# A change to a kernel

A Trainium2 kernel in raw Bass. Each change is traced through the code before it is run; then its result is given, and at the end why.

## The inputs

From the reference program:

~~~python
kernel_name = 'mk_gnn_preln_d2_gnn_r32_72d554'
~~~

The reference program's inputs, by name, type and shape:

~~~text
x: float32 [3125, 256]
src: int32 [53125]
dst: int32 [53125]
edge_attr_64: float32 [53125, 64]
L0_gnn_W1: float32 [64, 256]
L0_gnn_b1: float32 [256]
L0_gnn_W2: float32 [256, 256]
L0_gnn_b2: float32 [256]
L0_gnn_U1: float32 [512, 256]
L0_gnn_c1: float32 [256]
L0_gnn_U2: float32 [256, 256]
L0_gnn_c2: float32 [256]
L1_gnn_W_in: float32 [256, 256]
L1_gnn_b_in: float32 [256]
L1_gnn_W_out: float32 [256, 256]
L1_gnn_b_out: float32 [256]
~~~

## The kernel

This version passes the check below. Parts that the changes do not touch are left out, as marked.

~~~python
import concourse.bass as bass
from concourse import mybir
from contextlib import ExitStack
FP32 = mybir.dt.float32
FP16 = mybir.dt.float16
BF16 = mybir.dt.bfloat16
FP8 = mybir.dt.float8e4
I32 = mybir.dt.int32
U32 = mybir.dt.uint32
ALU = mybir.AluOpType
ACT = mybir.ActivationFunctionType
AX = mybir.AxisListType
N_NODES = 3125
N_EDGES = 53125
D = 256
R = 64
P = 125
NT = N_NODES // P
EC = N_EDGES // P
NSTEPS = 6
EPS = 1e-5
WIN = 128
GW = 1
# ... lines 24 to 42 left out
BATCH = 4
NB = (PATCHES + BATCH - 1) // BATCH
RING = 3
LAG = 33
SL = 5
# ... lines 48 to 54 left out
CH = 5
NCHUNK = NT // CH
LOW = 2048.0
WIDE = 112
PARTS = ((0, WIDE), (WIDE, P))
LAND = 16 * len(PARTS)
def move(eng, to, of, landed):
    for a, b in PARTS:
        eng.dma_start(to[a:b], of[a:b]).then_inc(landed, 16)
class Link:
    def __init__(self, eng, sem):
        self.eng, self.sem, self.n = eng, sem, 0
    def __call__(self, ins):
        self.n += 1
        ins.then_inc(self.sem, 1)
        self.eng.wait_ge(self.sem, self.n)
# ... lines 71 to 90 left out
def prepare(nc, t, x, src, dst, attr, in_order, h_dram, ids_dram, W1, b1, W2, b2):
    with ExitStack() as ctx:
        sb = lambda n, s, d: ctx.enter_context(nc.sbuf_tensor(n, s, d))
        sem = lambda n: ctx.enter_context(nc.semaphore(n))
# ... lines 95 to 101 left out
        after = sb("after", [CHK, (N_EDGES - 1) // CHK], I32)
# ... lines 103 to 120 left out
        made, chain, var_ready, std_ready, norm_ready, h_ready, h_out = (
            sem(n) for n in ("made", "prep_chain", "var_ready", "std_ready", "norm_ready", "h_ready", "h_out"))
        ids_copied, w_in, starts_set, rows_at, raw_floats, raw_turned = (
# ... lines 124 to 134 left out
        block = ctx.enter_context(nc.Block())
        @block.sync
        def _(sp):
            sp.dma_start(t.dst_i[:, :], dst.rearrange("(p c) -> p c", p=P)).then_inc(ids_in, 16)
            sp.dma_start(here[:, :], dst[0:N_EDGES - 1].rearrange("(p c) -> p c", p=CHK)).then_inc(next_in, 16)
            sp.dma_start(after[:, :], dst[1:N_EDGES].rearrange("(p c) -> p c", p=CHK)).then_inc(next_in, 16)
            x_v = x.rearrange("(n p) d -> p n d", p=P)
            for c in range(CHUNKS):
                move(sp, xs[:, c * XC:(c + 1) * XC, :], x_v[:, c * XC:(c + 1) * XC, :], x_in[c])
            h_v = h_dram.rearrange("(n p) d -> p n d", p=P)
            for c in range(CHUNKS):
                sp.wait_ge(h_ready, c + 1)
                move(sp, h_v[:, c * XC:(c + 1) * XC, :], hs[:, c * XC:(c + 1) * XC, :], h_out)
            sp.wait_ge(h_out, LAND * CHUNKS)
            sp.wait_ge(ids_copied, 32)
            sort_sync(sp)
        @block.gpsimd
        def _(pool):
# ... lines 153 to 177 left out
        def _(pe):
            pe.wait_ge(made, 13)
            for b in range(NT):
                pe.wait_ge(hot_made, b + 2)
                last = nc.tensor.matmul(ps_hot[0:NT, 0:EC], pick[:, NT - 1 - b:2 * NT - 1 - b], hot[:, b, :],
                                        start=(b == 0), stop=(b == NT - 1))
            last.then_inc(histogram, 1)
            pe.wait_ge(groups_ready, 1)
            nc.tensor.matmul(ps[:, 0:1], t.before[0:NT, :], groups, start=True, stop=True).then_inc(ends_set, 1)
            pe.wait_ge(passed_ready, 1)
            for c in range(IDC):
                last = nc.tensor.matmul(ps_start[0:IDW, c:c + 1], passed[0:NT - 1, 1, c * IDW:(c + 1) * IDW], t.ones[0:NT - 1, 0:1],
                                        start=True, stop=True)
            last.then_inc(starts_set, 1)
            for k in range(2):
                last = nc.tensor.matmul(ps_row[:, k, 0:NG], t.ones[0:NT - 1, :], passed[0:NT - 1, k, :], start=True, stop=True)
            pe.wait_ge(falls_ready, 1)
            nc.tensor.matmul(ps_row[:, 1, NG:NG + 1], t.ones[0:CHK, :], falls[:, :], start=True, stop=True).then_inc(rows_set, 1)
            turn_ids(nc, pe, t, raw_f, ps_ids, raw_floats, raw_turned)
            sort_tensor(pe)
        @block.scalar
        def _(act):
            for odd in range(2):
                act.dma_start(t.w1[odd * R:(odd + 1) * R, :], W1).then_inc(w_in, 16)
            act.dma_start(t.w2[:, :, :], W2.rearrange("(m p) n -> p m n", p=128)).then_inc(w_in, 16)
            act.dma_start(t.b1c[:, :], b1.rearrange("(m p) -> p m", p=128), allow_slow_non_contiguous=True).then_inc(w_in, 16)
            act.dma_start(t.b2_all[:, :], b2.partition_broadcast(128)).then_inc(w_in, 16)
            for k, a in enumerate((src, dst)):
                act.dma_start(ids_dram[k].rearrange("(o n) -> o n", o=1), a.rearrange("(o n) -> o n", o=1)).then_inc(ids_copied, 16)
            for c in range(CHUNKS):
                at = slice(c * XC, (c + 1) * XC)
                act.wait_ge(var_ready, c + 1)
                nc.scalar.activation(rstd[:, at], nmr[:, at], ACT.Sqrt).then_inc(std_ready, 1)
                act.wait_ge(norm_ready, c + 1)
                for n in range(c * XC, (c + 1) * XC):
                    last = nc.scalar.activation(hs[:, n, :], xs[:, n, :], ACT.Relu, bias=nmr[:, n:n + 1],
                                                scale=rstd[:, n:n + 1])
                last.then_inc(h_ready, 1)
                if c == 2:
                    act.wait_ge(rows_set, 1)
                    nc.scalar.copy(t.group_bucket[:, :], ps_row[:, 0, 0:NG]).then_inc(bucket_set, 1)
                    nc.scalar.copy(t.group_bucket_i[:, :], ps_row[:, 0, 0:NG])
            act.wait_ge(w_in, 5 * 16)
        @block.vector
        def _(dve):
# ... lines 223 to 285 left out
def edge_sort(nc, t, ctx, src, attr, in_order, ids_dram, order_known, raw, raw_f, ps_ids, raw_in, raw_floats, raw_turned):
    sb = lambda n, s, d: ctx.enter_context(nc.sbuf_tensor(n, s, d))
    sem = lambda n: ctx.enter_context(nc.semaphore(n))
# ... lines 289 to 303 left out
    ids_in, chain, filled, passed, counted, totals, all_scattered, ids_copied = (
# ... lines 305 to 310 left out
    def sync(sp):
# ... lines 312 to 316 left out
        with sp.If(sp.value_load(t.unsorted[0:1, 0:1], min_val=0, max_val=N_EDGES) > 0):
# ... lines 318 to 325 left out
            for k in range(2):
                sp.dma_start(ids_dram[k].rearrange("(o n) -> o n", o=1), in_order[k].rearrange("(o n) -> o n", o=1)).then_inc(ids_copied, 16)
            sp.wait_ge(ids_copied, 32)
    def gpsimd(pool):
        pool.memset(t.gate_cell[:, :], 0.0).then_inc(passed, 1)
        def scatter(q, turn):
# ... lines 332 to 334 left out
            for s in range(SLOT):
                at = slot_pos[:, q, s:s + 1].bitcast(U32)
                for to, what in zip(in_order, (slot_src[:, q, s:s + 1], slot_dst[:, q, s:s + 1], attrs[:, q, s, :])):
                    to = to if len(to.shape) == 2 else to.rearrange("(n o) -> n o", o=1)
# ... lines 339 to 341 left out
        with pool.If(pool.value_load(t.unsorted[0:1, 0:1], min_val=0, max_val=N_EDGES) > 0):
# ... lines 343 to 348 left out
            pool.sem_inc(all_scattered, 1)
            gather_ids(pool, t, raw, in_order[0:2], raw_in)
    def tensor(pe):
        pe.wait_ge(order_known, 1)
        with pe.If(pe.value_load(t.unsorted[0:1, 0:1], min_val=0, max_val=N_EDGES) > 0):
            pe.wait_ge(counted, 1)
            nc.tensor.matmul(ps[:, 0:NPATCH], t.before[0:P, :], cnt[:, :], start=True, stop=True)
            nc.tensor.matmul(ps[:, 128:128 + NPATCH], t.ones[0:P, :], cnt[:, :], start=True, stop=True).then_inc(totals, 1)
            turn_ids(nc, pe, t, raw_f, ps_ids, raw_floats, raw_turned, 1)
    def vector(dve):
        v = nc.vector
        def fill(c, q, turn, landed):
# ... lines 361 to 363 left out
            v.tensor_copy(slot_src[:, q, :], src_i[:, bass.ds(c * SLOT, SLOT)]).then_inc(chain, 1)
            v.tensor_copy(slot_dst[:, q, :], t.dst_i[:, bass.ds(c * SLOT, SLOT)]).then_inc(chain, 1)
            v.tensor_copy(slot_pos[:, q, :], pos_i[:, bass.ds(c * SLOT, SLOT)]).then_inc(filled, 1)
        dve.wait_ge(order_known, 1)
        with dve.If(dve.value_load(t.unsorted[0:1, 0:1], min_val=0, max_val=N_EDGES) > 0):
# ... lines 369 to 375 left out
            with dve.Fori(0, NPATCH) as b:
                v.tensor_scalar(hot[:, :], patch[:, :], t.cols[0:P, bass.ds(b, 1)], None, ALU.is_equal).then_inc(chain, 1)
                dve.wait_ge(chain, b * 2 + (n1 + 1))
                v.tensor_reduce(cnt[:, bass.ds(b, 1)], hot[:, :], AX.X, ALU.add).then_inc(chain, 1)
                dve.wait_ge(chain, b * 2 + (n1 + 2))
            link.n = n1 + 2 * NPATCH
            dve.sem_inc(counted, 1)
# ... lines 383 to 388 left out
            with dve.Fori(0, NPATCH) as b:
                v.tensor_scalar(hot[:, :], patch[:, :], t.cols[0:P, bass.ds(b, 1)], None, ALU.is_equal).then_inc(chain, 1)
                dve.wait_ge(chain, b * 4 + (n2 + 1))
                v.tensor_tensor_scan(rank[:, :], hot[:, :], zeros[:, :], base[:, bass.ds(b, 1)], ALU.add, ALU.add).then_inc(chain, 1)
                dve.wait_ge(chain, b * 4 + (n2 + 2))
                v.tensor_tensor(hot[:, :], hot[:, :], rank[:, :], ALU.mult).then_inc(chain, 1)
                dve.wait_ge(chain, b * 4 + (n2 + 3))
                v.tensor_tensor(pos[:, :], pos[:, :], hot[:, :], ALU.add).then_inc(chain, 1)
                dve.wait_ge(chain, b * 4 + (n2 + 4))
# ... lines 398 to 406 left out
            dve.wait_ge(chain, link.n + 2 * NCH)
# ... lines 408 to 412 left out
        self.n, self.half, self.slot = slots * k + c, (slots // ring) * k + c // ring, c % ring
        self.deep, self.round = c % slots, k + c // slots
def need(eng, sem, value):
    if not isinstance(value, int) or value > 0:
        eng.wait_ge(sem, value)
# ... lines 418 to 430 left out
def split_row(nc, link, t, parts, row, work):
    v = nc.vector
    hi, rest = work[:, 0, :], work[:, 1, :]
    acc = work[:, 2, :]
    link(v.tensor_copy(parts[:, :], row[:, :]))
    link(v.tensor_copy(hi, parts[:, :]))
    link(v.tensor_scalar(acc, hi, t.ident[0:3, 0:1], None, ALU.mult))
    link(v.tensor_tensor(rest, row[:, :], hi, ALU.subtract))
    link(v.tensor_copy(parts[:, :], rest))
    link(v.tensor_copy(hi, parts[:, :]))
    link(v.scalar_tensor_tensor(out=acc, in0=hi, scalar=t.ident[0:3, 1:2], in1=acc, op0=ALU.mult, op1=ALU.add))
    link(v.tensor_tensor(rest, rest, hi, ALU.subtract))
    link(v.scalar_tensor_tensor(out=acc, in0=rest, scalar=t.ident[0:3, 2:3], in1=acc, op0=ALU.mult, op1=ALU.add))
    link(v.tensor_copy(parts[:, :], acc))
def edge_messages(nc, t, h_dram, attr, attr_in_order, U1, c1, U2, c2, Win, bin_):
    with ExitStack() as ctx:
        sb = lambda n, s, d: ctx.enter_context(nc.sbuf_tensor(n, s, d))
        pb = lambda n, s: ctx.enter_context(nc.psum_tensor(n, s, FP32))
        sem = lambda n: ctx.enter_context(nc.semaphore(n))
        w1, w2, b1c = t.w1, t.w2, t.b1c
        at = sb("attr_tile", [128, 2, NW, R], FP32)
# ... lines 452 to 459 left out
        psT = pb("psT", [128, 512])
# ... lines 461 to 465 left out
        (chain, opened, turned, copied, up_done, hid_ready, half_done, gate_done, seeded, gate_ready,
         msg_ready, high_ready, low_ready, hot_ready, sum_done, sum_added) = (sem("m_" + n) for n in names)
        rec_in = [sem("rec_in0"), sem("rec_in1")]
        hg_in = [sem(f"hg_in{q}") for q in range(DEEP)]
        DEPTH = 4
        LOADS = NW * 16
        block = ctx.enter_context(nc.Block())
        @block.sync
        def _(sp):
            def loads(attr):
                def step(back):
# ... lines 477 to 480 left out
                    for j in range(NW):
                        row = sp.value_load(t.group_row[0:1, bass.ds(g.n * NW + j, 1)], min_val=0, max_val=N_EDGES - GRP)
                        sp.dma_start(at[:, g.slot, j, :], attr[bass.ds(row, WIN), :]).then_inc(rec_in[g.slot], 16)
# ... lines 484 to 491 left out
            sp.dma_start(t.c2_all[:, :], c2.partition_broadcast(128)).then_inc(t.w_node, 16)
            sp.dma_start(t.wi[:, :, :], Win.rearrange("(m p) n -> p m n", p=128)).then_inc(t.w_node, 16)
            sp.dma_start(t.bir[:, :], bin_.partition_broadcast(3)).then_inc(t.w_node, 16)
            sp.dma_start(t.bi_all[:, :], bin_.partition_broadcast(128)).then_inc(t.w_node, 16)
        @block.gpsimd
        def _(pool):
            for n in range(TURNS):
                if n >= DEEP:
                    pool.wait_ge(msg_ready, n - DEEP + 1)
                for j in range(n * NW, (n + 1) * NW):
                    pool.indirect_dma_start(
                        out=hg[:, n % DEEP, j % NW, :], out_offset=None, in_=h_dram[:, :],
                        in_offset=bass.IndirectOffsetOnAxis(ap=t.src_of[:, j:j + 1].bitcast(U32), axis=0)
                    ).then_inc(hg_in[n % DEEP], 16)
        @block.tensor
        def _(pe):
# ... lines 508 to 525 left out
            def step(back):
                g = back(0)
                if g is not None:
                    pe.wait_ge(rec_in[g.slot], g.half * LOADS + LOADS)
# ... lines 530 to 533 left out
                    last.then_inc(turned, 1)
# ... lines 535 to 540 left out
                if g is not None:
                    pe.wait_ge(copied, g.n + 1)
# ... lines 543 to 560 left out
        def _(act):
# ... lines 562 to 568 left out
            def step(back):
                g = back(0)
                if g is not None:
                    act.wait_ge(turned, g.n + 1)
                    need(act, up_done, g.n - 1)
                    nc.scalar.copy(rT[:, g.slot, :], psT[:, 0:2 * WIN]).then_inc(copied, 1)
                g = back(3)
                if g is not None:
                    act.wait_ge(msg_ready, g.n + 1)
                    need(act, sum_done, (g.n - 1) * NW)
                    nc.scalar.mul(msg_hi[:, g.slot, :, 0:D], msg[:, :, :], MSG_SCALE / 2).then_inc(high_ready, 1)
# ... lines 580 to 587 left out
                if g is not None:
                    need(act, msg_ready, g.n)
                    for half, done in enumerate((half_done, gate_done)):
                        at = slice(2 * half, 2 * half + 2)
                        act.wait_ge(done, g.n + 1)
                        nc.scalar.activation(gate[:, at, :], psG[:, at, :], ACT.Tanh, scale=0.5).then_inc(gate_ready, 1)
# ... lines 594 to 597 left out
        def _(dve):
# ... lines 599 to 608 left out
            def step(back):
                g4 = back(4)
                if g4 is not None:
                    _, buckets = nc.values_load_multi_w_load_instructions(
# ... lines 613 to 617 left out
                if g is not None:
                    dve.wait_ge(high_ready, g.n + 1)
                    v.scalar_tensor_tensor(out=msg_lo[:, g.slot, :, :], in0=msg[:, :, :], scalar=MSG_SCALE / 2,
                                           in1=msg_hi[:, g.slot, :, 0:D], op0=ALU.mult, op1=ALU.subtract).then_inc(low_ready, 1)
# ... lines 622 to 640 left out
def node_stage(nc, t, y_dram, ids_dram):
    with ExitStack() as ctx:
        sb = lambda n, s, d: ctx.enter_context(nc.sbuf_tensor(n, s, d))
        pb = lambda n, s: ctx.enter_context(nc.psum_tensor(n, s, FP32))
        sem = lambda n: ctx.enter_context(nc.semaphore(n))
# ... lines 646 to 674 left out
        psT = pb("psT1", [128, 2, 512])
# ... lines 676 to 683 left out
        (chain, scaled_u, turned_, copied, up_done, hid_ready, down_done, base_set, base_ready, x1_ready,
         var_ready, std_ready, norm_ready, h2_ready, turned2, copied2, in_done, act_ready, acc_ready,
         high_ready, rest_ready, low_ready, stored) = (sem("n_" + n) for n in names)
        names = ["made", "split_ready", "summed", "starts_ready", "rows_set", "rows_ready", "raw_in", "raw_floats", "raw_turned",
                 "raw_placed", "squared", "norms", "norm_set", "b_split"]
        (made, split_ready, summed, starts_ready, rows_set, rows_ready, raw_in, raw_floats, raw_turned,
         raw_placed, squared, norms, norm_set, b_split) = (sem("q_" + n) for n in names)
# ... lines 691 to 700 left out
        block = ctx.enter_context(nc.Block())
        @block.sync
        def _(sp):
            for p in range(NP):
                sp.wait_ge(acc_ready, p + 1)
                move(sp, y_v[:, tiles(p), :], t.acc[:, tiles(p), :], stored)
            sp.wait_ge(stored, LAND * NP)
        @block.gpsimd
        def _(pool):
# ... lines 710 to 713 left out
            for s in range(STEPS):
                if s < NP:
                    pool.tensor_tensor(t.x1[:, tiles(s), :], t.x1[:, tiles(s), :], t.h[:, tiles(s), :], ALU.add).then_inc(base_set, 1)
# ... lines 717 to 727 left out
                if p >= 0:
                    pool.wait_ge(rest_ready, p + 1)
                    pool.tensor_scalar(t.term[0][:, tiles(p), D:2 * D], rest[:, 0:len(PAIRS[p]), :], LOW, None, ALU.mult).then_inc(low_ready, 1)
        @block.tensor
        def _(pe):
            pe.wait_ge(t.w_node, 16 * NODE_LOADS)
            for s in range(STEPS):
                if s < NP:
                    for n in PAIRS[s]:
                        if n > 1:
                            pe.wait_ge(copied, n - 1)
                        for m in range(4):
                            of = t.h[:, n, m * 128:(m + 1) * 128] if m < 2 else t.sums[:, n, (m - 2) * 128:(m - 1) * 128]
                            last = nc.tensor.transpose(psT[:, n % 2, m * P:(m + 1) * P], of, t.ident[0:P, 0:P])
                        last.then_inc(turned_, 1)
# ... lines 743 to 753 left out
                if 0 <= p < NP:
                    if p == 0:
                        pe.wait_ge(scaled_u, 1)
                    pe.wait_ge(copied, PAIRS[p][-1] + 1)
# ... lines 758 to 780 left out
                if 0 <= p < NP:
                    pe.wait_ge(hid_ready, p + 1)
                    if p > 0:
                        pe.wait_ge(x1_ready, p)
# ... lines 785 to 798 left out
                if 0 <= p < NP:
                    if p == 0:
                        pe.wait_ge(b_split, 1)
# ... lines 802 to 810 left out
        def _(act):
            act.wait_ge(t.w_node, 16 * NODE_LOADS)
            for s in range(STEPS):
                p = s - OUT
                if p >= 0:
                    act.wait_ge(in_done, p + 1)
                    if p > 0:
                        act.wait_ge(acc_ready, p)
                    nc.scalar.activation(sg[:, 0:len(PAIRS[p]), :], psY[0:P, 0:len(PAIRS[p]), :], ACT.Silu).then_inc(act_ready, 1)
                if s < NP:
                    for i, n in enumerate(PAIRS[s]):
                        act.wait_ge(turned_, n + 1)
                        if s > 1 and i == 0:
                            act.wait_ge(up_done, s - 1)
                        nc.scalar.copy(catT[:, s % 2, :, i * P:(i + 1) * P],
                                       psT[:, n % 2, 0:4 * P].rearrange("p (m c) -> p m c", m=4)).then_inc(copied, 1)
# ... lines 827 to 847 left out
                if p >= 0:
                    act.wait_ge(acc_ready, p + 1)
                    nc.scalar.copy(t.term[0][:, tiles(p), 0:D], t.acc[:, tiles(p), :]).then_inc(high_ready, 1)
        @block.vector
        def _(dve):
# ... lines 853 to 860 left out
            v.tensor_tensor(split.rearrange("p (b q) -> p b q", q=PPT), deg[:, :].rearrange("p (b o) -> p b o", o=1).to_broadcast([P, NT, PPT]),
                            in_patch[:, :].rearrange("p (o q) -> p o q", o=1).to_broadcast([P, NT, PPT]), ALU.mult).then_inc(split_ready, 1)
# ... lines 863 to 866 left out
            dve.sem_inc(b_split, 1)
# ... lines 868 to 914 left out
            for s in range(STEPS):
                p = s - OUT
                if p >= 0:
                    at, n = tiles(p), len(PAIRS[p])
                    dve.wait_ge(act_ready, p + 1)
                    v.tensor_scalar(t.acc[:, at, :], sg[:, 0:n, :], t.scale[0:P, 0:1], None, ALU.mult).then_inc(acc_ready, 1)
                p = s - DOWN
                if 0 <= p < NP:
# ... lines 923 to 925 left out
                    v.tensor_tensor(t.x1[:, at, :], t.x1[:, at, :], psV[0:P, 0:len(PAIRS[p]), :], ALU.add).then_inc(x1_ready, 1)
                    dve.wait_ge(x1_ready, p + 1)
# ... lines 928 to 961 left out
                if p >= 0:
                    at, n = tiles(p), len(PAIRS[p])
                    dve.wait_ge(high_ready, p + 1)
                    if p > 0:
# ... lines 966 to 972 stand in the diff
        term, acc = t.term, t.acc
        low = sb("low_sum", [P, SL, D], FP32)
        rest = low
        val = sb("val", [P, SL, D], FP32)
        cols_rep = sb("cols_rep", [128, 128, BATCH], FP16)
        hot_part = sb("hot_part", [128, RING, 128, BATCH], FP16)
        hot_key = sb("hot_key", [128, RING, 128, BATCH], FP16)
        pieces = [[(b, max(q * BATCH, b * PPT), min((q + 1) * BATCH, (b + 1) * PPT))
                   for b in range(q * BATCH // PPT, (min((q + 1) * BATCH, PATCHES) - 1) // PPT + 1)] for q in range(NB)]
        piece_at = [sum(len(p) for p in pieces[:q]) for q in range(NB + 1)]
        filled = sb("counts_filled", [P, piece_at[NB]], FP32)
# ... lines 984 to 989 stand in the diff
         made, hot_ready, window_done, taken, full_set, full_all, crowd_set, chain) = (sem("f_" + n) for n in names)
        one = lambda a: a.rearrange("p (o d) -> p o d", o=1)
        batch_of = lambda w: w // BATCH
# ... lines 993 to 999 stand in the diff
                with eng.Fori(1, NT // SL) as k:
                    for n in range(SL):
                        do(i, Turn(k, n, SL), at)
        @block.gpsimd
        def _(pool):
            pool.iota(cols_rep[:, :, :], pattern=[[1, 128], [0, BATCH]], base=0, channel_multiplier=0,
                      allow_small_or_imprecise_dtypes=True).then_inc(made, 1)
            pool.memset(t.counts[:, :, N_NODES:CW], 0.0).then_inc(made, 1)
# ... lines 1008 to 1013 stand in the diff
                pe_at = t.counts[0:P, b, k * P:k * P + 128]
                return nc.tensor.matmul(ps[b % SL][:, 0:2 * D], pe_at, term[n][:, k, :], start=(k == 0), stop=(k == NT - 1))
            pe.wait_ge(made, 3)
            for w in range(PATCHES + LAG):
                if w < PATCHES:
# ... lines 1019 to 1023 left out
                    last = nc.tensor.matmul(ps_count[q % 2][:, j * KEYS5:(j + 1) * KEYS5], hot_part[:, q % RING, :, j],
# ... lines 1025 to 1027 left out
                if w >= LAG:
                    b, k = divmod(w - LAG, NT)
                    if k == 0:
                        pe.wait_ge(taken, batch_of(b * PPT + PPT - 1) + 1)
                        if b >= SL:
                            pe.wait_ge(val_ready, b - SL + 1)
# ... lines 1034 to 1036 left out
            def step(odd, at):
                for n in range(NT):
                    pe.wait_ge(val_ready, at + (n - SL + 1))
                    for k in range(NT):
                        if n == 0:
# ... lines 1042 to 1049 stand in the diff
                act.wait_ge(window_done, q + 1)
                for s, (b, w0, w1) in enumerate(pieces[q]):
                    bucket = t.counts[0:P, b, 0:N_NODES].rearrange("p (k c l) -> p k c l", k=NT, l=Q5)
                    j0, n = w0 - q * BATCH, w1 - w0
                    last = nc.scalar.activation(
                        bucket[:, :, w0 - b * PPT:w1 - b * PPT, :],
                        ps_count[q % 2][0:P, j0 * KEYS5:(j0 + n) * KEYS5].rearrange("p (j k l) -> p k j l", k=NT, l=Q5), ACT.Copy,
                        accum_out=filled[:, piece_at[q] + s:piece_at[q] + s + 1], saturate=False)
                last.then_inc(taken, 1)
            def lower(i, tile, q, n):
                act.wait_ge(product, n + 1)
                need(act, val_ready, n - SL + 1)
                nc.scalar.activation(low[:, q, :], ps[q][0:P, D:2 * D], ACT.Copy,
                                     scale=t.inv_deg[:, 1, i, tile]).then_inc(low_ready, 1)
            def upper(i, tile, q, n):
                act.wait_ge(val_ready, n + 1)
                nc.scalar.copy(term[(i + 1) % 2][:, tile, 0:D], one(val[:, q, :])).then_inc(high_ready, 1)
            def remainder(i, tile, q, n):
                act.wait_ge(rest_ready, n + 1)
                nc.scalar.mul(term[(i + 1) % 2][:, tile, D:2 * D], one(rest[:, q, :]), LOW).then_inc(term_ready, 1)
            last_at = done_at(NT - 1)
            for q in range(last_at + 7):
                if q < NB:
                    take(q)
                for b in range(NT):
                    for after, do in ((1, lower), (3, upper), (6, remainder)):
                        if q == done_at(b) + after:
                            do(0, slice(b, b + 1), b % SL, b)
# ... lines 1078 to 1087 stand in the diff
            link = Link(dve, chain)
            def hot(q):
                if q >= RING:
                    dve.wait_ge(window_done, q - RING + 1)
                for to, of in ((hot_part, t.patch_part), (hot_key, t.patch_key)):
                    n = 128 if to is hot_part else KEYS5
                    last = v.tensor_tensor(to[:, q % RING, 0:n, :], cols_rep[:, 0:n, :],
                                           of[:, q * BATCH:(q + 1) * BATCH].rearrange("p (o j) -> p o j", o=1).to_broadcast([128, n, BATCH]),
                                           ALU.is_equal)
                last.then_inc(hot_ready, 1)
            def value(i, tile, q, n):
                dve.wait_ge(low_ready, n + 1)
                need(dve, acc_ready, n - SL + 1)
                v.scalar_tensor_tensor(out=val[:, q, :], in0=ps[q][0:P, 0:D], scalar=t.inv_deg[:, 0, i, tile],
                                       in1=low[:, q, :], op0=ALU.mult, op1=ALU.add).then_inc(val_ready, 1)
            def residue(i, tile, q, n):
                if i < NSTEPS - 1:
                    dve.wait_ge(high_ready, n + 1)
                    v.tensor_tensor(rest[:, q, :], val[:, q, :], term[(i + 1) % 2][:, tile, 0:D].rearrange("p o d -> p (o d)"),
                                    ALU.subtract).then_inc(rest_ready, 1)
                else:
                    dve.wait_ge(val_ready, n + 1)
                a = acc[:, tile, :]
                v.tensor_tensor(a, a, one(val[:, q, :]), ALU.add).then_inc(acc_ready, 1)
            dve.wait_ge(made, 3)
            last_at = done_at(NT - 1)
            for q in range(last_at + RING + 3):
# ... lines 1115 to 1119 left out
                for b in range(NT):
                    for after, do in ((RING, value), (RING + 2, residue)):
                        if q == done_at(b) + after:
                            do(0, slice(b, b + 1), b % SL, b)
# ... lines 1124 to 1128 left out
            link(v.tensor_tensor(fullest[:, 2:3], fullest[:, 2:3], fullest[:, 3:4], ALU.max))
            link(v.tensor_scalar(t.crowded[:, :], fullest[:, 2:3], 0.0, None, ALU.is_gt))
            def do(i, g, at):
                tile = bass.ds(g.n, 1)
# ... lines 1133 to 1140 stand in the diff
        acc = t.acc
        total = sb("total", [P, NT, D], FP32)
        rows = sb("rows", [128, 2, GW, D], FP32)
        idx = sb("row_idx", [128, 2, GW], I32)
# ... lines 1145 to 1150 stand in the diff
        next_in = [sem("e_next_in0"), sem("e_next_in1")]
        tiled = lambda a: a.rearrange("(n p) d -> p n d", p=P)
        block = ctx.enter_context(nc.Block())
        crowded = lambda eng: eng.If(eng.value_load(t.crowded[0:1, 0:1], min_val=0, max_val=1) > 0)
        @block.sync
        def _(sp):
            with crowded(sp):
                sp.dma_start(acc[:, :, :], tiled(y_dram)).then_inc(acc_in, 16)
                for i in range(NSTEPS):
                    def step(back):
                        g = back(0)
                        if g is None:
                            return
                        n = g.n + i * NG
                        need(sp, ids_ready, n - 1)
                        row = sp.value_load(t.group_row[0:1, bass.ds(g.n, 1)], min_val=0, max_val=N_EDGES - GRP)
                        sp.dma_start(idx_next[:, g.slot, :], ids_dram[0][bass.ds(row, GRP)].rearrange("(p j) -> p j", j=GW)
                                     ).then_inc(next_in[g.slot], 16)
                    pipeline(sp, NG, 0, step)
# ... lines 1170 to 1175 stand in the diff
                pool.memset(t.gate_cell[:, :], 0.0).then_inc(passed, 1)
                for i in range(NSTEPS):
                    def step(back):
                        g = back(0)
                        if g is None:
                            return
                        n = g.n + i * NG
                        need(pool, product, n - 1)
                        pool.wait_ge(ids_ready, n + 1)
                        if i > 0 and isinstance(g.n, int):
                            pool.wait_ge(stored, 16 * i)
                        pool.wait_ge(passed, n + 1)
                        pool.tensor_tensor(t.gate_cell[:, 1:2], t.gate_cell[:, 0:1], t.gate_cell[:, 0:1], ALU.add).then_inc(passed, 1)
                        for j in range(GW):
                            pool.indirect_dma_start(
                                out=rows[:, g.slot, j, :], out_offset=None, in_=(term_dram if i else y_dram)[:, :],
                                in_offset=bass.IndirectOffsetOnAxis(ap=idx[:, g.slot, j:j + 1].bitcast(U32), axis=0)
                            ).then_inc(rows_in[g.slot], 16)
                    pipeline(pool, NG, 0, step)
        landed = lambda i, g: (g.half + i * (NG // 2)) * (16 * GW)
        @block.tensor
        def _(pe):
            with crowded(pe):
                for i in range(NSTEPS):
                    def step(back):
                        g = back(0)
                        if g is None:
                            return
                        n = g.n + i * NG
                        pe.wait_ge(rows_in[g.slot], landed(i, g) + 16 * GW)
                        pe.wait_ge(hot_ready, n + 1)
                        need(pe, added, n - 1 + (i + 1) if not isinstance(n, int) or n > 1 else 0)
                        for j in range(GW):
                            last = nc.tensor.matmul(ps[g.slot][0:P, 0:D], hot[:, g.slot, j, :], rows[:, g.slot, j, :],
# ... lines 1210 to 1215 stand in the diff
            with crowded(dve):
                for i in range(NSTEPS):
                    if i > 0:
                        dve.wait_ge(stored, 16 * i)
                    v.memset(total[:, :, :], 0.0).then_inc(added, 1)
                    def step(back):
                        g = back(0)
                        if g is not None:
                            n = g.n + i * NG
                            need(dve, rows_in[g.slot], landed(i, g))
                            dve.wait_ge(next_in[g.slot], (g.half + i * (NG // 2)) * 16 + 16)
                            v.tensor_copy(idx[:, g.slot, :], idx_next[:, g.slot, :]).then_inc(ids_ready, 1)
                            need(dve, product, n - 1)
                            v.tensor_tensor(hot[:, g.slot, :, :], t.cols[:, 0:P].rearrange("p (o c) -> p o c", o=1).to_broadcast([128, GW, P]),
                                            t.local_of[:, bass.ds(g.n * GW, GW)].rearrange("p (j o) -> p j o", o=1).to_broadcast([128, GW, P]),
                                            ALU.is_equal).then_inc(hot_ready, 1)
                        g = back(1)
                        if g is not None:
# ... lines 1234 to 1238 left out
                            v.tensor_tensor(at_b, at_b, ps[g.slot][0:P, 0:D].rearrange("p (o d) -> p o d", o=1), ALU.add).then_inc(added, 1)
                    pipeline(dve, NG, 1, step)
                    dve.wait_ge(added, (i + 1) * (NG + 1))
                    v.tensor_tensor(total[:, :, :], total[:, :, :],
                                    t.inv_deg[:, 0, i, :].rearrange("p (n o) -> p n o", o=1).to_broadcast([P, NT, D]),
                                    ALU.mult).then_inc(term_ready, 1)
                    dve.wait_ge(term_ready, i + 1)
                    if i == 0:
                        dve.wait_ge(acc_in, 16)
                    else:
# ... lines 1249 to 1254 stand in the diff
                                   src[:, u // 2, (u % 2) * 128:(u % 2 + 1) * 128], ident[0:P, 0:P])
    return last
def turned(psT, out):
# ... lines 1258 to 1338 stand in the diff
    dram = lambda n, s: nc.dram_tensor(n, s, FP32).ap()
    h_dram = dram("h_nodes", [N_NODES, D])
    in_order = (nc.dram_tensor("src_in_order", [N_EDGES], I32).ap(), nc.dram_tensor("dst_in_order", [N_EDGES], I32).ap(),
                dram("attr_in_order", [N_EDGES, R]))
    ids_dram = [nc.dram_tensor(n, [N_EDGES], I32).ap() for n in ("edge_src", "edge_dst")]
    y_dram = dram("y_nodes", [N_NODES, D])
    term_dram = dram("gathered_term", [N_NODES, D])
    t = Tables()
    with ExitStack() as ctx:
        keep = lambda scope: (lambda n, s, d: scope.enter_context(nc.sbuf_tensor(n, s, d)))
        sb = keep(ctx)
        t.ident = sb("ident", [128, 128], FP32)
        t.ones_h = sb("ones_h", [128, 128], BF16)
# ... lines 1352 to 1355 left out
        t.scale = sb("scale", [128, 2], FP32)
        t.inv_deg = sb("inv_deg", [P, 2, NSTEPS, NT], FP32)
        t.crowded = sb("crowded", [128, 1], I32)
# ... lines 1359 to 1361 left out
        t.x1 = sb("x1", [P, NT, D], FP32)
        t.acc = sb("acc", [P, NT, D], FP32)
        t.term = [sb("term0", [P, NT, 2 * D], FP16)]
        t.group_row = sb("group_row", [128, NG], I32)
        t.local_of = sb("local_of", [128, NG * GW], FP32)
        t.chunk_in = [ctx.enter_context(nc.semaphore(f"chunk_in{c}")) for c in range(NCHUNK)]
        with ExitStack() as nodes:
            sb = keep(nodes)
            t.before = sb("before", [128, 128], FP32)
            t.ones = sb("ones", [128, 128], FP32)
# ... lines 1372 to 1390 left out
            t.w_node = nodes.enter_context(nc.semaphore("w_node"))
            t.h = sb("h", [P, NT, D], FP32)
            with ExitStack() as edges:
                sb = keep(edges)
                t.dst_i = sb("dst_i", [P, EC], I32)
                t.dst_f = sb("dst_f", [P, EC], FP32)
                t.cols_i = sb("cols_i", [128, COLS], I32)
                t.cols_all = sb("cols_all", [128, COLS], FP32)
# ... lines 1399 to 1410 stand in the diff
    import numpy as _np
    import concourse.bacc as _bacc
    from concourse import mybir as _mybir
# ... lines 1414 to 1427 left out
~~~

## The check

Each version is built for the chip and then run in the instruction-level simulator with its race detector on. The run must end, and the outputs must be finite and agree with the reference within bounds. A version can fail by a data race, a semaphore race, a deadlock, NaN or inf, wrong values, a read of memory that it has not written, or a refusal by the build. The simulator fills memory that was never written with NaN and refuses most reads of bytes that still belong to an earlier tile.

## Change 1, to the kernel above

~~~diff
--- before.py
+++ after.py
@@ -966,7 +966,7 @@
                         dve.wait_ge(low_ready, p)
                     v.tensor_tensor(rest[:, 0:n, :], t.acc[:, at, :], t.term[0][:, at, 0:D], ALU.subtract).then_inc(rest_ready, 1)
             dve.wait_ge(low_ready, NP)
-def diffusion(nc, t):
+def diffusion(nc, t, Wout, bout, out):
     with ExitStack() as ctx:
         sb = lambda n, s, d: ctx.enter_context(nc.sbuf_tensor(n, s, d))
         sem = lambda n: ctx.enter_context(nc.semaphore(n))
@@ -984,6 +984,15 @@
         fullest = sb("fullest", [128, 4], FP32)
         ps = [ctx.enter_context(nc.psum_tensor(f"ps_term{i}", [128, 512], FP32)) for i in range(SL)]
         ps_count = [ctx.enter_context(nc.psum_tensor(f"ps_count{i}", [128, 512], FP32)) for i in range(2)]
+        result = term[0].bitcast(FP32)
+        bo_all = sb("bo_all", [128, D], FP32)
+        dT = hot_part[:, :, :, :].rearrange("p r c j -> p (r c j)")[:, 0:8 * P].bitcast(FP32).rearrange("p (s m c) -> p s m c", s=2, m=2)
+        w_out, x1_ready, turned3, copied3, out_done, result_ready, stored = (
+            sem("r_" + n) for n in ("w_out", "x1_ready", "turned", "copied", "out_done", "result_ready", "stored"))
+        psD = ps_count[0][:, :].rearrange("p (s m c) -> p s m c", s=2, m=2)
+        psO = ps_count[1][:, :].rearrange("p (s d) -> p s d", s=2)
+        LAST = (NSTEPS - 1) * NT
+        PARCELS = ((0, 5), (5, 10), (10, 15), (15, 20), (20, 24), (24, NT))
         names = ["product", "low_ready", "val_ready", "high_ready", "rest_ready", "term_ready", "acc_ready",
                  "made", "hot_ready", "window_done", "taken", "full_set", "full_all", "crowd_set", "chain"]
         (product, low_ready, val_ready, high_ready, rest_ready, term_ready, acc_ready,
@@ -993,7 +1002,7 @@
         done_at = lambda b: batch_of(b * NT + NT - 1 + LAG)
         block = ctx.enter_context(nc.Block())
         def later(eng, do):
-            for i in range(1, NSTEPS):
+            for i in range(1, NSTEPS - 1):
                 at = i * NT
                 for n in range(SL):
                     do(i, Turn(0, n, SL), at)
@@ -1008,6 +1017,17 @@
             pool.memset(fullest[:, :], 0.0).then_inc(made, 1)
             pool.wait_ge(full_set, 1)
             pool.partition_all_reduce(fullest[:, 1:2], fullest[:, 0:1], 128, bass.bass_isa.ReduceOp.max).then_inc(full_all, 1)
+            pool.wait_ge(w_out, 32)
+            pool.tensor_tensor(t.x1[:, :, :], t.x1[:, :, :], bo_all[0:P, :].rearrange("p (o d) -> p o d", o=1).to_broadcast([P, NT, D]),
+                               ALU.add).then_inc(x1_ready, 1)
+        @block.sync
+        def _(sp):
+            sp.dma_start(t.wo[:, :, :], Wout.rearrange("(m p) n -> p m n", p=128)).then_inc(w_out, 16)
+            sp.dma_start(bo_all[:, :], bout.partition_broadcast(128)).then_inc(w_out, 16)
+            for a, b in PARCELS:
+                sp.wait_ge(result_ready, b)
+                move(sp, out.rearrange("(n p) d -> p n d", p=P)[:, a:b, :], result[:, a:b, :], stored)
+            sp.wait_ge(stored, LAND * len(PARCELS))
         @block.tensor
         def _(pe):
             def spread(n, b, k):
@@ -1042,8 +1062,32 @@
                             pe.wait_ge(term_ready, at + (k + 1 - NT))
                         last = spread(odd, n, k)
                     last.then_inc(product, 1)
+                    if at == LAST:
+                        turn_out(n - 1)
+                        multiply_out(n - 2)
+            def turn_out(n):
+                if n >= 0:
+                    pe.wait_ge(acc_ready, LAST + n + 1)
+                    if n > 1:
+                        pe.wait_ge(copied3, n - 1)
+                    for m in range(2):
+                        last = nc.tensor.transpose(psD[:, n % 2, m, 0:P], acc[:, n, m * 128:(m + 1) * 128], t.ident[0:P, 0:P])
+                    last.then_inc(turned3, 1)
+            def multiply_out(n):
+                if n >= 0:
+                    if n == 0:
+                        pe.wait_ge(w_out, 32)
+                    pe.wait_ge(copied3, n + 1)
+                    if n > 1:
+                        pe.wait_ge(result_ready, n - 1)
+                    for m in range(2):
+                        last = nc.tensor.matmul(psO[0:P, n % 2, :], dT[:, n % 2, m, :], t.wo[:, m, :], start=(m == 0), stop=(m == 1))
+                    last.then_inc(out_done, 1)
             for i in range(1, NSTEPS):
                 step(i % 2, i * NT)
+            turn_out(NT - 1)
+            multiply_out(NT - 2)
+            multiply_out(NT - 1)
         @block.scalar
         def _(act):
             def take(q):
@@ -1078,10 +1122,17 @@
             def do(i, g, at):
                 tile = bass.ds(g.n, 1)
                 lower(i, tile, g.slot, g.n + at)
-                if i < NSTEPS - 1:
-                    upper(i, tile, g.slot, g.n + at)
-                    remainder(i, tile, g.slot, g.n + at)
+                upper(i, tile, g.slot, g.n + at)
+                remainder(i, tile, g.slot, g.n + at)
             later(act, do)
+            for n in range(NT + 1):
+                if n < NT:
+                    lower(NSTEPS - 1, slice(n, n + 1), n % SL, LAST + n)
+                if n > 0:
+                    act.wait_ge(turned3, n)
+                    if n > 2:
+                        act.wait_ge(out_done, n - 2)
+                    nc.scalar.activation(dT[:, (n - 1) % 2, :, :], psD[:, (n - 1) % 2, :, 0:P], ACT.Copy, scale=t.scale[:, 1:2]).then_inc(copied3, 1)
         @block.vector
         def _(dve):
             v = nc.vector
@@ -1133,8 +1184,17 @@
                 value(i, tile, g.slot, g.n + at)
                 residue(i, tile, g.slot, g.n + at)
             later(dve, do)
-            dve.wait_ge(acc_ready, NSTEPS * NT)
-def gathered_diffusion(nc, t, y_dram, term_dram, ids_dram):
+            for n in range(NT + 2):
+                if n < NT:
+                    value(NSTEPS - 1, slice(n, n + 1), n % SL, LAST + n)
+                    residue(NSTEPS - 1, slice(n, n + 1), n % SL, LAST + n)
+                if n == 2:
+                    dve.wait_ge(x1_ready, 1)
+                    dve.wait_ge(term_ready, LAST)
+                if n > 1:
+                    dve.wait_ge(out_done, n - 1)
+                    v.tensor_tensor(result[:, n - 2, :], t.x1[:, n - 2, :], psO[0:P, (n - 2) % 2, :], ALU.add).then_inc(result_ready, 1)
+def gathered_diffusion(nc, t, y_dram, term_dram, ids_dram, out):
     with ExitStack() as ctx:
         sb = lambda n, s, d: ctx.enter_context(nc.sbuf_tensor(n, s, d))
         sem = lambda n: ctx.enter_context(nc.semaphore(n))
@@ -1145,6 +1205,14 @@
         idx_next = sb("row_idx_next", [128, 2, GW], I32)
         hot = sb("hot_row", [128, 2, GW, P], FP32)
         ps = [ctx.enter_context(nc.psum_tensor(f"ps_gather{i}", [128, 512], FP32)) for i in range(2)]
+        acc_c = t.acc[:, :, :].rearrange("p (c n) d -> p c n d", n=CH)
+        x1_c = t.x1[:, :, :].rearrange("p (c n) d -> p c n d", n=CH)
+        dT = sb("dT_all", [128, 2, 2 * CH * P], FP32)
+        psT = ctx.enter_context(nc.psum_tensor("psT3", [128, 3, 512], FP32))
+        psO = ctx.enter_context(nc.psum_tensor("psO", [128, 3, 512], FP32))
+        out_c = lambda c: out.rearrange("(c n p) d -> c p n d", n=CH, p=P)[c]
+        turned_, copied, out_done, res_ready, out_stored = (
+            sem("o_" + n) for n in ("turned", "copied", "out_done", "res_ready", "stored"))
         names = ["chain", "acc_in", "ids_ready", "hot_ready", "product", "added", "term_ready", "stored", "passed"]
         chain, acc_in, ids_ready, hot_ready, product, added, term_ready, stored, passed = (sem("e_" + n) for n in names)
         rows_in = [sem("rows_in0"), sem("rows_in1")]
@@ -1170,6 +1238,10 @@
                     sp.wait_ge(term_ready, i + 1)
                     sp.dma_start(tiled(term_dram), total[:, :, :]).then_inc(stored, 16)
                 sp.wait_ge(stored, 16 * NSTEPS)
+                for c in range(NCHUNK):
+                    sp.wait_ge(res_ready, c + 1)
+                    move(sp, out_c(c), x1_c[:, c, :, :], out_stored)
+                sp.wait_ge(out_stored, LAND * NCHUNK)
         @block.gpsimd
         def _(pool):
             with crowded(pool):
@@ -1210,6 +1282,27 @@
                                                     start=(j == 0), stop=(j == GW - 1))
                         last.then_inc(product, 1)
                     pipeline(pe, NG, 0, step)
+                pe.wait_ge(chain, NSTEPS)
+                for c in range(NCHUNK + 1):
+                    if c < NCHUNK:
+                        if c > 0:
+                            pe.wait_ge(copied, c)
+                        turn_chunk(nc, psT, acc_c[:, c, :, :], t.ident).then_inc(turned_, 1)
+                    if c > 0:
+                        pe.wait_ge(copied, c)
+                        if c > 1:
+                            pe.wait_ge(res_ready, c - 1)
+                        multiply_chunk(nc, psO, dT[:, (c - 1) % 2, :], t.wo).then_inc(out_done, 1)
+        @block.scalar
+        def _(act):
+            with crowded(act):
+                for c in range(NCHUNK):
+                    act.wait_ge(turned_, c + 1)
+                    if c > 1:
+                        act.wait_ge(out_done, c - 1)
+                    for of, to in turned(psT, dT[:, c % 2, :]):
+                        last = nc.scalar.activation(to, of, ACT.Copy, scale=t.scale[:, 1:2])
+                    last.then_inc(copied, 1)
         @block.vector
         def _(dve):
             v = nc.vector
@@ -1249,6 +1342,11 @@
                         dve.wait_ge(chain, i)
                     v.tensor_tensor(acc[:, :, :], acc[:, :, :], total[:, :, :], ALU.add).then_inc(chain, 1)
                     dve.wait_ge(chain, i + 1)
+                for c in range(NCHUNK):
+                    dve.wait_ge(out_done, c + 1)
+                    for of, to in products(psO, x1_c[:, c, :, :]):
+                        last = v.tensor_tensor(to, to, of, ALU.add)
+                    last.then_inc(res_ready, 1)
 def turn_chunk(nc, psT, src, ident):
     for u in range(2 * CH):
         last = nc.tensor.transpose(psT[:, u // 4, (u % 4) * P:(u % 4 + 1) * P],
@@ -1258,81 +1356,17 @@
     full = 2 * CH // 4
     return [(psT[:, 0:full, 0:4 * P], out[:, 0:full * 4 * P].rearrange("p (b c) -> p b c", b=full)),
             (psT[:, full, 0:(2 * CH - 4 * full) * P], out[:, full * 4 * P:2 * CH * P])]
-def multiply_chunk(nc, psO, xT, w, ones, bias_parts):
+def multiply_chunk(nc, psO, xT, w):
     for n in range(CH):
         to = psO[0:P, n // 2, (n % 2) * D:(n % 2 + 1) * D]
         for m in range(2):
             u = 2 * n + m
-            nc.tensor.matmul(to, xT[:, u * P:(u + 1) * P], w[:, m, :], start=(m == 0), stop=False)
-        last = nc.tensor.matmul(to, ones[0:3, 0:P], bias_parts[:, :], start=False, stop=True)
+            last = nc.tensor.matmul(to, xT[:, u * P:(u + 1) * P], w[:, m, :], start=(m == 0), stop=(m == 1))
     return last
 def products(psO, tiles):
     even = CH // 2
     return [(psO[0:P, 0:even, :].rearrange("p b (h d) -> p (b h) d", h=2), tiles[:, 0:2 * even, :]),
             (psO[0:P, even:even + 1, 0:D], tiles[:, 2 * even:CH, :])]
-def node_output(nc, t, Wout, bout, out):
-    with ExitStack() as ctx:
-        sb = lambda n, s, d: ctx.enter_context(nc.sbuf_tensor(n, s, d))
-        pb = lambda n, s: ctx.enter_context(nc.psum_tensor(n, s, FP32))
-        sem = lambda n: ctx.enter_context(nc.semaphore(n))
-        wo = sb("wo", [128, 2, D], FP32)
-        bor = sb("bor", [3, D], FP32)
-        bow = sb("bow", [3, 3, D], FP32)
-        bop = sb("bop", [3, D], BF16)
-        acc = t.acc[:, :, :].rearrange("p (c n) d -> p c n d", n=CH)
-        x1 = t.x1[:, :, :].rearrange("p (c n) d -> p c n d", n=CH)
-        dT = sb("dT", [128, 2, 2 * CH * P], FP32)
-        psT = pb("psT3", [128, 3, 512])
-        psO = pb("psO", [128, 3, 512])
-        names = ["w_in", "b_split", "chain", "turned", "copied", "out_done", "res_ready"]
-        w_in, b_split, chain, turned_, copied, out_done, res_ready = (sem("o_" + n) for n in names)
-        stored = sem("out_stored")
-        block = ctx.enter_context(nc.Block())
-        rows = lambda a, c: a.rearrange("(c n p) d -> c p n d", n=CH, p=P)[c]
-        @block.sync
-        def _(sp):
-            sp.dma_start(wo[:, :, :], Wout.rearrange("(m p) n -> p m n", p=128)).then_inc(w_in, 16)
-            for c in range(NCHUNK):
-                sp.wait_ge(res_ready, c + 1)
-                move(sp, rows(out, c), x1[:, c, :, :], stored)
-            sp.wait_ge(stored, LAND * NCHUNK)
-        @block.tensor
-        def _(pe):
-            for c in range(NCHUNK + 1):
-                if c < NCHUNK:
-                    if c > 0:
-                        pe.wait_ge(copied, c)
-                    turn_chunk(nc, psT, acc[:, c, :, :], t.ident).then_inc(turned_, 1)
-                if c > 0:
-                    if c == 1:
-                        pe.wait_ge(w_in, 4 * 16)
-                        pe.wait_ge(b_split, 1)
-                    pe.wait_ge(copied, c)
-                    if c > 1:
-                        pe.wait_ge(res_ready, c - 1)
-                    multiply_chunk(nc, psO, dT[:, (c - 1) % 2, :], wo, t.ones_h, bop).then_inc(out_done, 1)
-        @block.scalar
-        def _(act):
-            for r in range(3):
-                act.dma_start(bor[r:r + 1, :], bout.rearrange("(o n) -> o n", o=1)).then_inc(w_in, 16)
-            for c in range(NCHUNK):
-                act.wait_ge(turned_, c + 1)
-                if c > 1:
-                    act.wait_ge(out_done, c - 1)
-                for of, to in turned(psT, dT[:, c % 2, :]):
-                    last = nc.scalar.activation(to, of, ACT.Copy, scale=t.scale[:, 1:2])
-                last.then_inc(copied, 1)
-        @block.vector
-        def _(dve):
-            link = Link(dve, chain)
-            dve.wait_ge(w_in, 4 * 16)
-            split_row(nc, link, t, bop, bor, bow)
-            dve.sem_inc(b_split, 1)
-            for c in range(NCHUNK):
-                dve.wait_ge(out_done, c + 1)
-                for of, to in products(psO, x1[:, c, :, :]):
-                    last = nc.vector.tensor_tensor(to, to, of, ALU.add)
-                last.then_inc(res_ready, 1)
 class Tables:
     pass
 def gnn_kernel(nc, x, src, dst, attr, W1, b1, W2, b2, U1, c1, U2, c2, Win, bin_, Wout, bout, out):
@@ -1399,12 +1433,12 @@
                 prepare(nc, t, x, src, dst, attr, in_order, h_dram, ids_dram, W1, b1, W2, b2)
             edge_messages(nc, t, h_dram, attr, in_order[2], U1, c1, U2, c2, Win, bin_)
             node_stage(nc, t, y_dram, ids_dram)
+        t.wo = keep(ctx)("wo", [128, 2, D], FP32)
         with ExitStack() as graph:
             t.counts = graph.enter_context(nc.sbuf_tensor("counts", [128, NT, CW], FP8))
             t.term.append(graph.enter_context(nc.sbuf_tensor("term1", [P, NT, 2 * D], FP16)))
-            diffusion(nc, t)
-        gathered_diffusion(nc, t, y_dram, term_dram, ids_dram)
-        node_output(nc, t, Wout, bout, out)
+            diffusion(nc, t, Wout, bout, out)
+        gathered_diffusion(nc, t, y_dram, term_dram, ids_dram, out)
 _INS = ["x", "src", "dst", "edge_attr_64", "L0_gnn_W1", "L0_gnn_b1", "L0_gnn_W2", "L0_gnn_b2", "L0_gnn_U1", "L0_gnn_c1",
         "L0_gnn_U2", "L0_gnn_c2", "L1_gnn_W_in", "L1_gnn_b_in", "L1_gnn_W_out", "L1_gnn_b_out"]
 def kernel(**inputs):
~~~

### Trace

1. The diff, in order.
- `diffusion` gains `Wout, bout, out`.
- New names are `result` (FP32 view of `term[0]`), `bo_all`, `dT` (view of `hot_part`), seven semaphores, `psD` (view of `ps_count[0]`), `psO` (view of `ps_count[1]`), `LAST = 125` and `PARCELS`.
- `later` runs i = 1..4 only.
- Pool adds the bias to `t.x1`. A sync block loads `t.wo` and `bo_all` and stores parcels.
- PE gains `turn_out` and `multiply_out` in the last step. ACT and DVE get an unrolled last step.
- `gathered_diffusion` gains transposes, products and stores for the crowded case.
- `multiply_chunk` loses its bias matmul, and `node_output` goes.
- `t.wo` is allocated after the node scope closes.

2. Is the last step numerically complete? Step i reads `term[i % 2]` and `upper` writes `term[(i + 1) % 2]`. Step 5 reads `term[1]`, which is filled at i = 4. `later` covers i = 1..4, and i = 0 stands apart. `term_ready` reaches 5*25 = 125 = `LAST`. For n = 0, PE waits for `at + (k + 1 - NT)` = 101..125, so the counts agree.

3. May `result` overwrite `term[0]`? Its last readers are the matmuls of step 4 and `residue` at i = 3. Its last writers are `upper` and `remainder` at i = 3. DVE's first result write comes after `value(5, n=2)`, which waited on `low_ready` 128. That follows `product` 128, a matmul after all of step 4 on PE, where matmuls complete in order. `dve.wait_ge(term_ready, LAST)` covers ACT's writes. The view has 512 fp16 = 256 fp32 per tile, so its shape is [P, NT, D]. This reuse is ordered.

4. `dT` in `hot_part`: `8 * P` = 1000 fp16 = 500 fp32 = 2*2*125, inside 1536 fp16. PE read `hot_part` for the counts long before any `turned3`, and ACT writes only after `turned3`. Slot reuse is closed by `if n > 2: act.wait_ge(out_done, n - 2)`: the copy of tile 2 (n = 3) waits for 1, which is tile 0 multiplied.

5. Bias: Pool waits for `w_out` 32, the whole sum of the two loads, so an intermediate count cannot pass. DVE waits for `x1_ready` before reading `x1`. In the crowded case `x1` already holds the bias once, `result` lives elsewhere, and `multiply_chunk` adds no bias, so the second `out` is also right. The first output stores finish at `sp.wait_ge(stored, LAND * len(PARCELS))`, before the second ones.

6. Can the last step deadlock? At n = 0, PE spreads tile 0 and both helpers return. At n = 1 it spreads, then `turn_out(0)` waits for `acc_ready` 126, which DVE makes at its n = 0. At n = 2, `turn_out(1)` waits for 127, then `multiply_out(0)` waits for `copied3` 1, which ACT makes at its n = 1 after `turned3` 1. DVE at n = 2 waits for `out_done` 1.
In a middle trip, n = 12, `turn_out(11)` waits for `acc_ready` 137 and `copied3` 10. `multiply_out(10)` waits for `copied3` 11 and `result_ready` 9, which DVE makes at its n = 10. At the tail, `multiply_out(24)` waits for `copied3` 25 and `result_ready` 23. The latter is tile 22, stored by DVE at n = 24 on `out_done` 23. No cycle appears.

7. PSUM slots: do two `psD` slots share a bank? `ps_count[0]` is [128, 512] FP32, one 2 KiB bank. The split `(s m c)` with s = 2, m = 2 gives c = 128, so slot 0 is columns 0..255 and slot 1 is 256..511 of that same bank. `psO` likewise places slots 0 and 1 at columns 0..255 and 256..511 of `ps_count[1]`'s bank.

8. What orders PE's write of one slot against the reader of the other? `turn_out(n)` has `pe.wait_ge(copied3, n - 1)`, which covers copies of tiles 0..n-2. The copy of tile n-1 is not covered. `acc_ready` for tile n needs `lower(n)`, and ACT issues `lower(n)` before the copy of tile n-1 in the same trip, so that chain does not imply it. With n = 10, PE writes columns 0..255 while ACT may still read tile 9 in columns 256..511, over the same quadrants. Earlier, 25 spread matmuls usually separate the two in time, but they are no ordering.

9. The same for `psO`: `multiply_out(n)` waits for `result_ready` n-1, so tiles 0..n-2 are read and tile n-1 is not. At the tail, `multiply_out(23)` and `multiply_out(24)` are adjacent. The first releases DVE's read of slot 1 through `out_done` 24. The second needs `copied3` 25, whose copy was released by `turn_out(24)` before `multiply_out(23)`, and `result_ready` 23. Nothing makes it wait for `result_ready` 24. PE then writes slot 0 while DVE reads slot 1 of the same bank and quadrants. The Trainium skill's PSUM page says any two engines on one bank and quadrant at once collide, even at disjoint columns, and asks for semaphore guards by bank.

10. Do other places guard the bank? In `diffusion`, ACT reads `D:2 * D` and DVE reads `0:D` of `ps[q]`, yet `dve.wait_ge(low_ready, n + 1)` serializes them. The node stage gives each transpose slot 512 floats, `psT1` [128, 2, 512]. The double slots within one bank are new here. In the gathered part PE waits for `copied` c before rewriting `psT` and for `res_ready` c-1 before `psO`, so both are whole-buffer guards.

11. Operands: fp32 transposes take [125, 128] to [128, 125]. The product takes `dT` [128, 125] and `wo` [128, 256] into `psO[0:P]`. Pool touches SBUF only. Gathered PSUM is 2 + 3 + 3 = 8 banks and diffusion 5 + 2 = 7. SBUF grows by 2 KiB for `wo` and 1 KiB for `bo_all` beside `counts`; several resident tables are left out, so that total cannot be formed. `dT_all` takes 10,000 bytes after `counts` is gone.

12. Weighing: values, counts and progress hold. The fault met first is the unordered sharing of a bank, on `psD` between PE and ACT and on `psO` between PE and DVE, with direct overlap likely at `multiply_out(24)`. The remaining doubts are whether the detector judges by bank rather than by bytes, and a tight SBUF total. The forecast is a PSUM bank conflict reported as a data race.

Verdict before the run: it fails with a data race (chance of passing: 32 in 100).

### Result

The version failed with a data race.

~~~text
PsumBankConflict: PSUM bank conflict (core 0): PE WRITE(ps_count0) and the earlier Activation READ(ps_count0) both use PSUM bank 5, partitions 0-31, and nothing orders them: the earlier instruction is Activation instruction #1584 and engine PE is only synchronized with Activation instructions through #1583.
Prior Instruction I-13155 : ACT Activation wait:S[r_turned]>=1 out=[dt.float32@hot_part_set:[[768, 128], [1, 250]]] in=[dt.float32@ps_count0_set:[[512, 128], [128, 2], [1, 125]], 0, dt.float32@scale_set+1:[[2, 128], [1, 1]], 0] func=ActivationFunctionType.Copy  update:S[r_copied]++1
Current Instruction I-11091 :  PE Matmult wait:S[f_acc_ready]>=127 out=[dt.float32@ps_count0_set+256:[[512, 128], [1, 125]]] in=[dt.float32@ident_set:[[128, 125], [1, 125]], dt.float32@acc_set+256:[[6400, 125], [1, 128]]] start_tensor_calc=True stop_tensor_calc=True is_transpose=True tile_size=(128, 128) tile_position=(0, 0) 
~~~

## Why change 1 failed

Another version passed the same check. Against the failing version:

~~~diff
--- before.py
+++ after.py
@@ -1068,8 +1068,8 @@
             def turn_out(n):
                 if n >= 0:
                     pe.wait_ge(acc_ready, LAST + n + 1)
-                    if n > 1:
-                        pe.wait_ge(copied3, n - 1)
+                    if n > 0:
+                        pe.wait_ge(copied3, n)
                     for m in range(2):
                         last = nc.tensor.transpose(psD[:, n % 2, m, 0:P], acc[:, n, m * 128:(m + 1) * 128], t.ident[0:P, 0:P])
                     last.then_inc(turned3, 1)
@@ -1078,8 +1078,8 @@
                     if n == 0:
                         pe.wait_ge(w_out, 32)
                     pe.wait_ge(copied3, n + 1)
-                    if n > 1:
-                        pe.wait_ge(result_ready, n - 1)
+                    if n > 0:
+                        pe.wait_ge(result_ready, n)
                     for m in range(2):
                         last = nc.tensor.matmul(psO[0:P, n % 2, :], dT[:, n % 2, m, :], t.wo[:, m, :], start=(m == 0), stop=(m == 1))
                     last.then_inc(out_done, 1)
~~~

The message names `turn_out(1)`: it waits for `acc_ready` `LAST + n + 1` = 127 and writes `ps_count0` at +256, which is slot 1. The other party is ACT's `dT` copy of tile 0, reading slot 0 of the same 2 KiB bank after `r_turned` 1.

In the failing version `if n > 1: pe.wait_ge(copied3, n - 1)` gives no wait at n = 1, and later covers only tiles up to n - 2. That suits slots, not the bank. The `acc_ready` chain does not help. In its trip n = 1, ACT issues `lower` for tile 1 and then the copy of tile 0. So 127 proves ACT only up to that `lower`, which fits "only synchronized ... through #1583" against #1584.

The first hunk, `if n > 0: pe.wait_ge(copied3, n)`, requires the copy of tile n - 1 and removes the reported pair. The second, `pe.wait_ge(result_ready, n)`, does the same for `psO` between PE and DVE; no printed message reports that pair. Both are real completion waits, so they cure the fault.

The rule is in the PSUM skill page and the message: two engines must not use one bank and quadrant together, even at disjoint columns. A chip can raise `PSUM_COLLISION` and return wrong data. The 25 matmuls of the next tile probably hide the reported pair in time; the tail has none between (not run).

The trace in hindsight. Steps 7 and 8 decided it: both `psD` slots lie in one bank, and `acc_ready` for tile n reaches ACT only through `lower(n)`, not the copy of tile n-1. The message shows that at n = 1, with +256 and 127. 

Recounted: `LAST` 125, waits 101..125, `low_ready` 128, `acc_ready` 137 for tile 11, `dT` 500 of 768 fp32, `dT_all` 10,000 bytes; all hold.

Step 12 doubted whether the detector judges by bank and whether SBUF fits. The message settles the first; the program was built, which settles the second. Its "direct overlap likely" at `multiply_out(24)` is a guess at timing, not run. The `psO` fault of step 9 is gone in the passing version through `result_ready, n`. The SBUF total in step 11 rested on left-out tables.

To carry over. When a change places two pipeline slots in one PSUM bank, check that the writer of one slot waits for the other engine's read of the neighbouring slot too: a wait that frees only the slot being rewritten leaves the bank unguarded.
